# Rebalanced MLP tail: last-layer parts spread over both PE halves, with a 64-column padded W_top3 and a new completion order

A Trainium2 kernel in raw Bass, reviewed for correctness before it was run.

## The reference

~~~python
import numpy as np
import jax
import jax.numpy as jnp
def _softmax(x, axis=-1):
    return jax.nn.softmax(x, axis=axis)
def _gelu(x):
    return jax.nn.gelu(x, approximate=True)
def _silu(x):
    return jax.nn.silu(x)
def _sigmoid(x):
    return jax.nn.sigmoid(x)
def _layernorm(x, axis=-1, eps=1e-05):
    m = jnp.mean(x, axis=axis, keepdims=True)
    v = jnp.var(x, axis=axis, keepdims=True)
    return (x - m) / jnp.sqrt(v + eps)
def _scatter_add(tgt, idx, src, axis=0):
    return tgt.at[idx].add(src)
def _segment_sum(src, seg, n):
    return jax.ops.segment_sum(src, seg, n)
kernel_name = 'mk_dlrm_tower_d1_rec_r8_22454a'
def setup_inputs(seed: int=0):
    np.random.seed(seed)
    _w = jnp.asarray
    def _rec_inputs():
        import jax
        import jax.numpy as jnp
        _tk = jax.random.key(seed)
        dense_ctx = jax.random.normal(jax.random.fold_in(_tk, 190), (1024, 16), jnp.float32)
        ids = jnp.stack([jax.random.randint(jax.random.fold_in(_tk, 200 + f), (1024,), 0, v, jnp.int32) for f, v in enumerate([12500, 125000, 12500, 12500, 1000, 1250, 1250, 1250, 125000, 1250, 1250, 1250, 1000, 1000, 12500, 1000, 1000, 125000, 1000, 1000, 12500, 12500, 1250, 1250, 1000, 12500, 125000, 12500, 12500, 1000, 1000, 125000])], axis=1)
        tbl_0 = 0.05 * jax.random.normal(jax.random.fold_in(_tk, 500 + 0), (12500, 16), jnp.float32)
        tbl_1 = 0.05 * jax.random.normal(jax.random.fold_in(_tk, 500 + 1), (125000, 16), jnp.float32)
        tbl_2 = 0.05 * jax.random.normal(jax.random.fold_in(_tk, 500 + 2), (12500, 16), jnp.float32)
        tbl_3 = 0.05 * jax.random.normal(jax.random.fold_in(_tk, 500 + 3), (12500, 16), jnp.float32)
        tbl_4 = 0.05 * jax.random.normal(jax.random.fold_in(_tk, 500 + 4), (1000, 16), jnp.float32)
        tbl_5 = 0.05 * jax.random.normal(jax.random.fold_in(_tk, 500 + 5), (1250, 16), jnp.float32)
        tbl_6 = 0.05 * jax.random.normal(jax.random.fold_in(_tk, 500 + 6), (1250, 16), jnp.float32)
        tbl_7 = 0.05 * jax.random.normal(jax.random.fold_in(_tk, 500 + 7), (1250, 16), jnp.float32)
        tbl_8 = 0.05 * jax.random.normal(jax.random.fold_in(_tk, 500 + 8), (125000, 16), jnp.float32)
        tbl_9 = 0.05 * jax.random.normal(jax.random.fold_in(_tk, 500 + 9), (1250, 16), jnp.float32)
        tbl_10 = 0.05 * jax.random.normal(jax.random.fold_in(_tk, 500 + 10), (1250, 16), jnp.float32)
        tbl_11 = 0.05 * jax.random.normal(jax.random.fold_in(_tk, 500 + 11), (1250, 16), jnp.float32)
        tbl_12 = 0.05 * jax.random.normal(jax.random.fold_in(_tk, 500 + 12), (1000, 16), jnp.float32)
        tbl_13 = 0.05 * jax.random.normal(jax.random.fold_in(_tk, 500 + 13), (1000, 16), jnp.float32)
        tbl_14 = 0.05 * jax.random.normal(jax.random.fold_in(_tk, 500 + 14), (12500, 16), jnp.float32)
        tbl_15 = 0.05 * jax.random.normal(jax.random.fold_in(_tk, 500 + 15), (1000, 16), jnp.float32)
        tbl_16 = 0.05 * jax.random.normal(jax.random.fold_in(_tk, 500 + 16), (1000, 16), jnp.float32)
        tbl_17 = 0.05 * jax.random.normal(jax.random.fold_in(_tk, 500 + 17), (125000, 16), jnp.float32)
        tbl_18 = 0.05 * jax.random.normal(jax.random.fold_in(_tk, 500 + 18), (1000, 16), jnp.float32)
        tbl_19 = 0.05 * jax.random.normal(jax.random.fold_in(_tk, 500 + 19), (1000, 16), jnp.float32)
        tbl_20 = 0.05 * jax.random.normal(jax.random.fold_in(_tk, 500 + 20), (12500, 16), jnp.float32)
        tbl_21 = 0.05 * jax.random.normal(jax.random.fold_in(_tk, 500 + 21), (12500, 16), jnp.float32)
        tbl_22 = 0.05 * jax.random.normal(jax.random.fold_in(_tk, 500 + 22), (1250, 16), jnp.float32)
        tbl_23 = 0.05 * jax.random.normal(jax.random.fold_in(_tk, 500 + 23), (1250, 16), jnp.float32)
        tbl_24 = 0.05 * jax.random.normal(jax.random.fold_in(_tk, 500 + 24), (1000, 16), jnp.float32)
        tbl_25 = 0.05 * jax.random.normal(jax.random.fold_in(_tk, 500 + 25), (12500, 16), jnp.float32)
        tbl_26 = 0.05 * jax.random.normal(jax.random.fold_in(_tk, 500 + 26), (125000, 16), jnp.float32)
        tbl_27 = 0.05 * jax.random.normal(jax.random.fold_in(_tk, 500 + 27), (12500, 16), jnp.float32)
        tbl_28 = 0.05 * jax.random.normal(jax.random.fold_in(_tk, 500 + 28), (12500, 16), jnp.float32)
        tbl_29 = 0.05 * jax.random.normal(jax.random.fold_in(_tk, 500 + 29), (1000, 16), jnp.float32)
        tbl_30 = 0.05 * jax.random.normal(jax.random.fold_in(_tk, 500 + 30), (1000, 16), jnp.float32)
        tbl_31 = 0.05 * jax.random.normal(jax.random.fold_in(_tk, 500 + 31), (125000, 16), jnp.float32)
        _rk = jax.random.fold_in(_tk, 7)
        W_top1 = 0.0693375 * jax.random.normal(jax.random.fold_in(_tk, 801), (208, 512), jnp.float32)
        W_top2 = 0.0441942 * jax.random.normal(jax.random.fold_in(_tk, 802), (512, 256), jnp.float32)
        W_top3 = 0.0625 * jax.random.normal(jax.random.fold_in(_tk, 803), (256, 1), jnp.float32)
        b_top1 = jnp.zeros((512,), jnp.float32)
        b_top2 = jnp.zeros((256,), jnp.float32)
        return (dense_ctx, ids, tbl_0, tbl_1, tbl_2, tbl_3, tbl_4, tbl_5, tbl_6, tbl_7, tbl_8, tbl_9, tbl_10, tbl_11, tbl_12, tbl_13, tbl_14, tbl_15, tbl_16, tbl_17, tbl_18, tbl_19, tbl_20, tbl_21, tbl_22, tbl_23, tbl_24, tbl_25, tbl_26, tbl_27, tbl_28, tbl_29, tbl_30, tbl_31, W_top1, b_top1, W_top2, b_top2, W_top3)
    dense_ctx, ids, tbl_0, tbl_1, tbl_2, tbl_3, tbl_4, tbl_5, tbl_6, tbl_7, tbl_8, tbl_9, tbl_10, tbl_11, tbl_12, tbl_13, tbl_14, tbl_15, tbl_16, tbl_17, tbl_18, tbl_19, tbl_20, tbl_21, tbl_22, tbl_23, tbl_24, tbl_25, tbl_26, tbl_27, tbl_28, tbl_29, tbl_30, tbl_31, W_top1, b_top1, W_top2, b_top2, W_top3 = _rec_inputs()
    def _L0_rec_setup():
        import jax, jax.numpy as jnp
        import numpy as np
        B, M, D = (2048, 32, 16)
        LAYERS = [64, 64, 64]
        key = jax.random.key(seed)
        ks = jax.random.split(key, 4)
        inp = {'embeddings': jax.random.normal(ks[0], (B, M, D), dtype=jnp.float32)}
        hk_1 = M
        for i, hk in enumerate(LAYERS):
            scale = (2.0 / (M * hk_1 + hk)) ** 0.5
            inp[f'W{i}'] = jax.random.normal(ks[i + 1], (M, hk_1, hk), dtype=jnp.float32) * scale
            hk_1 = hk
        return inp
    _L0_rec_all = _L0_rec_setup()
    _L0_rec_in = {k: v for k, v in _L0_rec_all.items() if k in ('W0', 'W1', 'W2')}
    del _L0_rec_all
    return {'dense_ctx': dense_ctx, 'ids': ids, 'tbl_0': tbl_0, 'tbl_1': tbl_1, 'tbl_2': tbl_2, 'tbl_3': tbl_3, 'tbl_4': tbl_4, 'tbl_5': tbl_5, 'tbl_6': tbl_6, 'tbl_7': tbl_7, 'tbl_8': tbl_8, 'tbl_9': tbl_9, 'tbl_10': tbl_10, 'tbl_11': tbl_11, 'tbl_12': tbl_12, 'tbl_13': tbl_13, 'tbl_14': tbl_14, 'tbl_15': tbl_15, 'tbl_16': tbl_16, 'tbl_17': tbl_17, 'tbl_18': tbl_18, 'tbl_19': tbl_19, 'tbl_20': tbl_20, 'tbl_21': tbl_21, 'tbl_22': tbl_22, 'tbl_23': tbl_23, 'tbl_24': tbl_24, 'tbl_25': tbl_25, 'tbl_26': tbl_26, 'tbl_27': tbl_27, 'tbl_28': tbl_28, 'tbl_29': tbl_29, 'tbl_30': tbl_30, 'tbl_31': tbl_31, 'W_top1': W_top1, 'b_top1': b_top1, 'W_top2': W_top2, 'b_top2': b_top2, 'W_top3': W_top3, 'L0_rec_W0': _L0_rec_in['W0'], 'L0_rec_W1': _L0_rec_in['W1'], 'L0_rec_W2': _L0_rec_in['W2']}
def reference(dense_ctx, ids, tbl_0, tbl_1, tbl_2, tbl_3, tbl_4, tbl_5, tbl_6, tbl_7, tbl_8, tbl_9, tbl_10, tbl_11, tbl_12, tbl_13, tbl_14, tbl_15, tbl_16, tbl_17, tbl_18, tbl_19, tbl_20, tbl_21, tbl_22, tbl_23, tbl_24, tbl_25, tbl_26, tbl_27, tbl_28, tbl_29, tbl_30, tbl_31, W_top1, b_top1, W_top2, b_top2, W_top3, L0_rec_W0, L0_rec_W1, L0_rec_W2):
    import jax
    import jax.numpy as jnp
    def _L0_rec_ref(embeddings, W0, W1, W2):
        import jax, jax.numpy as jnp
        import numpy as np
        B, M, D = (2048, 32, 16)
        LAYERS = [64, 64, 64]
        x0 = embeddings
        xk = x0
        outs = []
        for W in (W0, W1, W2):
            xk = jax.nn.relu(jnp.einsum('bmd,bhd,mhk->bkd', x0, xk, W))
            outs.append(jnp.sum(xk, axis=2))
        return jnp.concatenate(outs, axis=1)
    e = jnp.stack([tbl_0[ids[:, 0]], tbl_1[ids[:, 1]], tbl_2[ids[:, 2]], tbl_3[ids[:, 3]], tbl_4[ids[:, 4]], tbl_5[ids[:, 5]], tbl_6[ids[:, 6]], tbl_7[ids[:, 7]], tbl_8[ids[:, 8]], tbl_9[ids[:, 9]], tbl_10[ids[:, 10]], tbl_11[ids[:, 11]], tbl_12[ids[:, 12]], tbl_13[ids[:, 13]], tbl_14[ids[:, 14]], tbl_15[ids[:, 15]], tbl_16[ids[:, 16]], tbl_17[ids[:, 17]], tbl_18[ids[:, 18]], tbl_19[ids[:, 19]], tbl_20[ids[:, 20]], tbl_21[ids[:, 21]], tbl_22[ids[:, 22]], tbl_23[ids[:, 23]], tbl_24[ids[:, 24]], tbl_25[ids[:, 25]], tbl_26[ids[:, 26]], tbl_27[ids[:, 27]], tbl_28[ids[:, 28]], tbl_29[ids[:, 29]], tbl_30[ids[:, 30]], tbl_31[ids[:, 31]]], axis=1)
    z = _L0_rec_ref(e, L0_rec_W0, L0_rec_W1, L0_rec_W2)
    z = z.reshape(z.shape[0], -1)
    h = jnp.concatenate([z, dense_ctx], axis=1)
    h = jnp.maximum(h @ W_top1 + b_top1, 0.0)
    h = jnp.maximum(h @ W_top2 + b_top2, 0.0)
    y = h @ W_top3
    return y
_drawn_inputs = setup_inputs
def setup_inputs(seed=0):
    import zlib
    import numpy as np
    out = dict(_drawn_inputs(seed))
    spreads = {'b_top1': (0.0, 2.0), 'b_top2': (0.0, 0.8)}
    factors = {'tbl_0': 8.0,
     'tbl_1': 8.0,
     'tbl_2': 8.0,
     'tbl_3': 8.0,
     'tbl_4': 8.0,
     'tbl_5': 8.0,
     'tbl_6': 8.0,
     'tbl_7': 8.0,
     'tbl_8': 8.0,
     'tbl_9': 8.0,
     'tbl_10': 8.0,
     'tbl_11': 8.0,
     'tbl_12': 8.0,
     'tbl_13': 8.0,
     'tbl_14': 8.0,
     'tbl_15': 8.0,
     'tbl_16': 8.0,
     'tbl_17': 8.0,
     'tbl_18': 8.0,
     'tbl_19': 8.0,
     'tbl_20': 8.0,
     'tbl_21': 8.0,
     'tbl_22': 8.0,
     'tbl_23': 8.0,
     'tbl_24': 8.0,
     'tbl_25': 8.0,
     'tbl_26': 8.0,
     'tbl_27': 8.0,
     'tbl_28': 8.0,
     'tbl_29': 8.0,
     'tbl_30': 8.0,
     'tbl_31': 8.0,
     'L0_rec_W0': 3.465,
     'L0_rec_W1': 8.0,
     'L0_rec_W2': 8.0,
     'dense_ctx': 7.3}
    for name, (base, spread) in spreads.items():
        noise = np.random.default_rng([zlib.crc32(name.encode()), seed]).standard_normal(out[name].shape)
        drawn = base * np.exp(spread * noise) if base else spread * noise
        out[name] = jnp.asarray(drawn.astype(out[name].dtype))
    for name, factor in factors.items():
        out[name] = (out[name] * factor).astype(out[name].dtype)
    return out
~~~

## The kernel before

This version passed the check below.

~~~python
from contextlib import ExitStack
import concourse.bass as bass
from concourse import mybir
F32 = mybir.dt.float32
I32 = mybir.dt.int32
ALU = mybir.AluOpType
ACT = mybir.ActivationFunctionType
AX_X = mybir.AxisListType.X
P = 128
BATCH = 1024
FIELDS = 32
DIM = 16
HK = 64
LAYERS = 3
THREADS = 2
ROWS = 32
COLS = ROWS * DIM
UNITS = BATCH // (THREADS * ROWS)
TILES = BATCH // P
STEPS = FIELDS // 2
B_GATHER = P // FIELDS
GATHERS = ROWS // B_GATHER
Q = P // FIELDS
Q_APART = STEPS // 2
KEPT = 2 * FIELDS + Q_APART
BLOCK = 4
BLOCKS = STEPS // BLOCK
FIRST_STEP = {1: 0, 2: 2 * BLOCK}
DOUBLES = STEPS // 2
AHEAD = 2
SUM_TILES = 4
L0_STEPS = SUM_TILES + 1
DVE_RING = 10
WARM_UP = 16
UNIT_SLOTS = 2 * STEPS + L0_STEPS
DELTA = 18
L2_SLOT = STEPS + L0_STEPS
LEAD = 5
SPLIT_BEGIN, SPLIT_PACE, SPLIT_L2 = DELTA - 15.5, 0.66, DELTA - 4
H1, H2 = 512, 256
REST = HK + DIM
MLP_CHUNKS = ((0, 512), (512, 384), (896, 128))
MLP_PARTS = [(layer, j) for layer, width in ((1, H1), (2, H2)) for j in range(width // HK)] + [(3, 0)]
MLP_STEPS = {1: 2, 2: H1 // P, 3: H2 // P}
MLP_LOADS = 16 * 6
def begin(c, j):
    return DELTA * c + UNIT_SLOTS * j
def split(c, j, layer):
    return (c, j) == (0, 0) and layer < 2
def sum_slot(c, j):
    if j < 0:
        return (-6, SPLIT_BEGIN + 4)[c]
    return begin(c, j) + (4 if j > 0 else (20, 10)[c])
def l0_slot(c, j):
    if j < 0:
        return (-L0_STEPS, SPLIT_L2 - 1.1)[c]
    return begin(c, j) + (26 if (c, j) == (0, 0) else STEPS)
def evac0_slot(c, j):
    if j < 0:
        return (-0.2, begin(1, 0) - 0.2)[c]
    return begin(c, j) + (32 if (c, j) == (0, 0) else 29)
def step_slot(c, j, layer, i):
    at = begin(c, j)
    if split(c, j, layer):
        return at + SPLIT_BEGIN + SPLIT_PACE * i
    if (c, j, layer) == (0, 0, 2):
        return at + SPLIT_L2 + i + (L0_STEPS if i >= 10 else 0)
    return at + (layer - 1) * L2_SLOT + i
def pool_doubles(c, j, layer):
    if j == 0 and layer == 1:
        return ()
    if j + AHEAD >= UNITS:
        return {1: (3, 6), 2: (3, 7)}[layer]
    return {1: (6,), 2: ((3, 7), (5,))[c]}[layer]
def by_pool(c, j, layer, i):
    return i // 2 in pool_doubles(c, j, layer)
def dve_positions(c, j, layer):
    return [i for i in range(STEPS) if not by_pool(c, j, layer, i)]
def dve_before(c, j, layer, i=0):
    whole = sum(len(dve_positions(c, n, l)) for n in range(j) for l in (1, 2))
    if layer == 2:
        whole += len(dve_positions(c, j, 1))
    return whole + sum(n < i for n in dve_positions(c, j, layer))
def pool_before(c, j, layer, i=0):
    whole = sum(len(pool_doubles(c, n, l)) for n in range(j) for l in (1, 2))
    if layer == 2:
        whole += len(pool_doubles(c, j, 1))
    return whole + sum(2 * d < i for d in pool_doubles(c, j, layer))
def dve_groups(c, j, layer):
    return [(i, 2) for i in range(0, STEPS, 2) if not by_pool(c, j, layer, i)]
def mlp_plan():
    first = [begin(c, UNITS - 1) + STEPS for c in range(THREADS)]
    last = [begin(c, UNITS) for c in range(THREADS)]
    layer1, layer2 = range(H1 // HK), range(H1 // HK, (H1 + H2) // HK)
    end = len(MLP_PARTS) - 1
    runs = [(0, first[0], [(0, i) for i in layer1[0:2]]),
            (1, first[1], [(0, i) for i in layer1[2:4]]),
            (0, last[0], [(0, i) for i in layer1[4:8]] + [(0, i) for i in layer2[0:2]]),
            (0, last[1], [(0, layer2[2])] + [(1, i) for i in layer1[0::2]] + [(2, i) for i in layer1[0::2]]
             + [(1, i) for i in layer2[0::2]] + [(0, end)] + [(2, i) for i in layer2[0::2]] + [(1, end), (2, end)]),
            (1, last[1], [(0, layer2[3])] + [(1, i) for i in layer1[1::2]] + [(2, i) for i in layer1[1::2]]
             + [(1, i) for i in layer2[1::2]] + [(2, i) for i in layer2[1::2]])]
    plan = []
    for half, at, parts in runs:
        for n, i in parts:
            steps = MLP_STEPS[MLP_PARTS[i][0]]
            one = MLP_CHUNKS[n][1] / COLS
            plan.append((at, one, half, n, i))
            at += steps * one
    return sorted(plan)
def mlp_done_order():
    ends = [(at + one * (MLP_STEPS[MLP_PARTS[i][0]] - 1), at, n, i, half) for at, one, half, n, i in mlp_plan()]
    return [(end + 1.2, n, i, half) for end, at, n, i, half in sorted(ends)]
def in_order(works):
    return [work[1:] for work in sorted(works, key=lambda work: work[0])]
def units():
    return [(c, j) for j in range(UNITS) for c in range(THREADS)]
def pe_order():
    works = []
    for c, j in [(c, -1) for c in range(THREADS)] + units():
        at = begin(c, j)
        if j >= 0:
            works += [(step_slot(c, j, layer, i), "step", c, j, layer, i) for layer in (1, 2) for i in range(STEPS)]
        if j + 1 < UNITS:
            works.append((sum_slot(c, j) + 0.5, "sums", c, j + 1, 0, 0))
            works += [(l0_slot(c, j) + i, "layer0", c, j + 1, 0, i) for i in range(L0_STEPS)]
    for number, (at, one, half, n, i) in enumerate(mlp_plan()):
        works += [(at + one * k, "mlp", number, half, n, i, k) for k in range(MLP_STEPS[MLP_PARTS[i][0]])]
    return in_order(works)
def z_slot(layer, tile):
    j = 2 * tile + 1
    return {0: evac0_slot(1, j - 1) + 4, 1: begin(1, j) + STEPS + 5, 2: begin(1, j + 1) + 2}[layer]
def act_order():
    works = []
    for c, j in [(c, -1) for c in range(THREADS)] + units():
        at = begin(c, j)
        if j >= 0:
            works.append((SPLIT_L2 - 1.1 if (c, j) == (0, 0) else at + STEPS, "finish", 1, c, j))
            works.append((at + UNIT_SLOTS, "finish", 2, c, j))
        if j + 1 < UNITS:
            works.append((sum_slot(c, j) + 1.5, "squares", 0, c, j + 1))
            works.append((evac0_slot(c, j), "finish", 0, c, j + 1))
    works += [(z_slot(layer, tile) + 1, "place", layer, tile, 0) for layer in range(LAYERS) for tile in range(TILES)]
    works += [(at, "mlp", half, n, i) for at, n, i, half in mlp_done_order()]
    return in_order(works)
def dve_order():
    works = []
    for c, j in units():
        at = begin(c, j)
        works += [(step_slot(c, j, 1, i) - LEAD, "product", c, j, 1, i, width) for i, width in dve_groups(c, j, 1)]
        earliest = SPLIT_L2 - 2 if (c, j) == (0, 0) else at + STEPS + 2.5
        works += [(max(step_slot(c, j, 2, i) - LEAD, earliest + i / 100), "product", c, j, 2, i, width)
                  for i, width in dve_groups(c, j, 2)]
    works += [(z_slot(layer, tile), "sum", layer, tile, 0, 0, 0) for layer in range(LAYERS) for tile in range(TILES)]
    return in_order(works)
def pool_order():
    works = []
    for c, j in units():
        at = begin(c, j)
        works += [(at + 2 * d - 5, "product", c, j, 1, d) for d in pool_doubles(c, j, 1)]
        works += [(max(step_slot(c, j, 2, 2 * d) - 5, SPLIT_L2 + 1 if (c, j) == (0, 0) else at + 20), "product", c, j, 2, d)
                  for d in pool_doubles(c, j, 2)]
        if j + AHEAD < UNITS:
            first, pace = ((SPLIT_L2 + 2, 1.6), (SPLIT_L2 + 14, 1.9))[c] if j == 0 else (at - 3, 3.7)
            works += [(first + pace * e, "gather", c, j + AHEAD, 0, e) for e in range(GATHERS)]
    return in_order(works)
def sp_order():
    works = []
    for c, j in units():
        at = begin(c, j)
        if j + 1 < UNITS:
            works.append((at + 22, "block", c, j + 1, 2))
            works.append((at + 26, "block", c, j + 1, 3))
        if j + 2 < UNITS:
            works.append((at + 28, "stage", c, j + 2, 0))
            works.append((at + 30, "block", c, j + 2, 0))
            works.append((at + 34, "block", c, j + 2, 1))
    works.append((begin(0, UNITS - 1) + 1, "mlp", 0, 0, 0))
    return in_order(works)
def cin_tower(nc, dense_ctx, ids, base, table, w_top1, b_top1, w_top2, b_top2, w_top3,
              w0_ab, w0_ba, w0_diag, in_pair, of_field, w1, w2, ident, out):
    with ExitStack() as ctx:
        def sb(name, shape, dt=F32):
            return ctx.enter_context(nc.sbuf_tensor(name, shape, dt))
        def psum(name, shape):
            return ctx.enter_context(nc.psum_tensor(name, shape, F32))
        def sem(name):
            return ctx.enter_context(nc.semaphore(name))
        def sems(name):
            return [sem(f"{name}{c}") for c in range(THREADS)]
        x0_rows = nc.dram_tensor("x0_rows", (THREADS * UNITS * KEPT, COLS), F32, kind="Internal").ap()
        x0_wide = sb("x0_wide", [P, THREADS, 6, BLOCK * COLS])
        dve_ring = sb("dve_ring", [P, THREADS, DVE_RING, COLS])
        pool_ring = sb("pool_ring", [P, THREADS, 2, COLS])
        gathered = sb("gathered", [P, THREADS, 2, GATHERS * DIM])
        pair_squares = sb("pair_squares", [P, THREADS, SUM_TILES, COLS])
        own_squares = sb("own_squares", [P, THREADS, COLS])
        x_sb = sb("x_sb", [P, 2, THREADS, COLS])
        layer_out = sb("layer_out", [P, LAYERS, 2, COLS])
        z_half = sb("z_half", [P, LAYERS, 2, ROWS])
        features = sb("features", [P, 2, BATCH])
        w0_sb = sb("w0_sb", [P, SUM_TILES, HK])
        w0d_sb = sb("w0d_sb", [P, HK])
        in_pair_sb = sb("in_pair_sb", [P, P])
        w_sb = [sb(f"w_sb{l}", [P, STEPS, HK]) for l in (1, 2)]
        ident_sb = sb("ident_sb", [P, P])
        idx = sb("idx", [P, THREADS * UNITS, GATHERS], I32)
        base_sb = sb("base_sb", [P, GATHERS], I32)
        acc = [psum(f"acc{i}", [P, COLS]) for i in range(2)]
        sums_ps = psum("sums_ps", [P, 2, COLS])
        x_ps = psum("x_ps", [P, 4, COLS])
        BANK = {(2, 0): 0, (1, 1): 1, (2, 1): 2, (1, 0): 3}
        w0b_sb = pool_ring[:, 0, 0, 0:SUM_TILES * HK].rearrange("p (t k) -> p t k", k=HK)
        of_field_sb = pool_ring[:, 0, 1, :].rearrange("p (t n) -> p t n", n=P)
        dense = pool_ring[:, 1, 0, 0:TILES * DIM].rearrange("p (t f) -> p t f", f=DIM)
        free0 = x0_wide[:, 0, 0:2, :].rearrange("p a n -> p (a n)")
        taken = [0]
        def mlp(n, rows=P):
            taken[0] += n
            return free0[0:rows, taken[0] - n:taken[0]]
        wt1 = mlp(2 * H1).rearrange("p (c j) -> p c j", c=2)
        wt2 = mlp(H1 // P * H2).rearrange("p (c j) -> p c j", j=H2)
        wt3 = mlp(H2 // P)
        b1 = mlp(H1 // HK)
        b2 = mlp(H2 // HK)
        y_sb = mlp(BATCH, 1)
        h1 = x0_wide[:, 1, 0:2, :].rearrange("p a (c n) -> p (a c) n", n=BATCH)
        h2 = pair_squares[:, 0].rearrange("p (c s) n -> p c (s n)", c=H2 // P)
        mlp_banks = [sums_ps[:, 0, :], sums_ps[:, 1, :], x_ps[:, BANK[1, 0], :], x_ps[:, BANK[2, 0], :]]
        mlp_starts = [(n, i) for _, _, _, n, i in mlp_plan()]
        mlp_ends = [(n, i) for _, n, i, _ in mlp_done_order()]
        def mlp_bank(n, i):
            return mlp_banks[mlp_starts.index((n, i)) % len(mlp_banks)]
        def mlp_count(n, i):
            return mlp_ends.index((n, i)) + 1
        weights = sem("weights")
        weights_b = sem("weights_b")
        step_weights = sem("step_weights")
        w0_added = sem("w0_added")
        w0_halved = sem("w0_halved")
        w0_summed = sem("w0_summed")
        idx_loaded = sem("idx_loaded")
        idx_made = sem("idx_made")
        rows_gathered = [sems(f"rows_gathered{h}_") for h in range(2)]
        x0_staged = sems("x0_staged")
        near_loaded = sems("near_loaded")
        x0_loaded = [sems(f"x0_loaded{i}_") for i in range(6)]
        sums_made = sem("sums_made")
        squares_made = sem("squares_made")
        dve_made = sems("dve_made")
        dve_used = sems("dve_used")
        pool_made = sems("pool_made")
        pool_used = sems("pool_used")
        layer0_done = sems("layer0_done")
        x_ps_made = {l: sems(f"x_ps_made{l}_") for l in (1, 2)}
        x_sb_made = {l: sems(f"x_sb_made{l}_") for l in (1, 2)}
        out_made = [sems(f"out_made{l}_") for l in range(LAYERS)]
        z_half_made = [sem(f"z_half_made{l}") for l in range(LAYERS)]
        z_made = [sem(f"z_made{l}") for l in range(LAYERS)]
        dense_loaded = sem("dense_loaded")
        mlp_loaded = sem("mlp_loaded")
        dense_turned = sem("dense_turned")
        dense_made = sem("dense_made")
        mlp_done = sem("mlp_done")
        hidden_made = sem("hidden_made")
        y_written = sem("y_written")
        def block_slot(j, block):
            return 2 * (j % 2) + block if block < 2 else 2 + block
        def block_loads(j, block):
            return 16 * (j + 1 if block >= 2 else j // 2 + 1)
        def wait_block(eng, c, j, block):
            eng.wait_ge(x0_loaded[block_slot(j, block)][c], block_loads(j, block))
        def wait_first_step(eng, c, j):
            eng.wait_ge(near_loaded[c], 16 * (j + 1))
        def wait_layer(eng, layer, c, j):
            if layer == 0:
                eng.wait_ge(layer0_done[c], j + 1)
            elif by_pool(c, j, layer, STEPS - 1):
                eng.wait_ge(pool_used[c], pool_before(c, j, layer, STEPS))
            else:
                eng.wait_ge(dve_used[c], dve_before(c, j, layer, STEPS))
        def step_at(layer, i):
            return (FIRST_STEP[layer] + i) % STEPS
        def x0_step(c, j, layer, i, width=1):
            t = step_at(layer, i)
            return x0_wide[:, c, block_slot(j, t // BLOCK), (t % BLOCK) * COLS:(t % BLOCK + width) * COLS]
        def sum_number(c, j):
            return THREADS * j + c
        def sum_banks(c, j):
            if (c, j) == (1, 0):
                return BANK[1, 1]
            return BANK[2, 0] if c == 0 and j != 1 else BANK[2, 1]
        def out_half(c):
            return slice(c * HK, (c + 1) * HK)
        def made_in(c, j, layer):
            if split(c, j, layer):
                first, second = slice(0, COLS // 2), slice(COLS // 2, COLS)
                return [(first, acc[0][out_half(0), first]), (second, acc[1][out_half(1), second])]
            return [(slice(0, COLS), acc[j % 2][out_half(c), :])]
        block = ctx.enter_context(nc.Block())
        @block.sync
        def _(sp):
            def rows_of(c, j):
                return x0_rows[(THREADS * j + c) * KEPT:(THREADS * j + c + 1) * KEPT, :]
            def stage(c, j):
                sp.wait_ge(rows_gathered[j % 2][c], 16 * GATHERS * (j // 2 + 1))
                rows, wide = rows_of(c, j), GATHERS * DIM
                sp.dma_start(bass.AP(rows.tensor, rows.offset, [[wide, P], [FIELDS * COLS, 2], [1, wide]]),
                             gathered[:, c, j % 2, :].unsqueeze(1).broadcast_to([P, 2, wide])).then_inc(x0_staged[c], 16)
                again = Q_APART * B_GATHER
                sp.dma_start(bass.AP(rows.tensor, rows.offset + 2 * FIELDS * COLS, [[wide, again], [1, wide]]),
                             gathered[0:again, c, j % 2, :]).then_inc(x0_staged[c], 16)
            def load_steps(c, j, t, n, done):
                rows = rows_of(c, j)
                src = bass.AP(rows.tensor, rows.offset + t * COLS,
                              [[COLS, FIELDS], [Q_APART * COLS, Q], [1, n * COLS]])
                sp.dma_start(x0_step(c, j, 1, t, n), src).then_inc(done, 16)
            def load_first_step(c, j):
                load_steps(c, j, 0, 1, near_loaded[c])
            def load_block(c, j, blk):
                first = 1 if blk == 0 else 0
                load_steps(c, j, blk * BLOCK + first, BLOCK - first, x0_loaded[block_slot(j, blk)][c])
            def block_read(c, j, blk):
                last = (BLOCK * blk - FIRST_STEP[2]) % STEPS + BLOCK
                sp.wait_ge(dve_made[c], dve_before(c, j, 2, last))
                if pool_before(c, j, 2, last):
                    sp.wait_ge(pool_made[c], pool_before(c, j, 2, last))
            sp.dma_start(idx[:], ids).then_inc(idx_loaded, 16)
            sp.dma_start(base_sb[:], base).then_inc(idx_loaded, 16)
            sp.dma_start(dense, dense_ctx.rearrange("(t p) f -> p t f", p=P)).then_inc(dense_loaded, 16)
            sp.dma_start(ident_sb[:], ident).then_inc(weights, 16)
            sp.dma_start(w0_sb[:], w0_ab).then_inc(weights_b, 16)
            sp.dma_start(w0b_sb, w0_ba).then_inc(weights_b, 16)
            sp.dma_start(of_field_sb, of_field).then_inc(weights, 16)
            sp.dma_start(w0d_sb[:], w0_diag).then_inc(weights, 16)
            sp.dma_start(in_pair_sb[:], in_pair).then_inc(weights, 16)
            sp.dma_start(w_sb[0][:], w1).then_inc(step_weights, 16)
            sp.dma_start(w_sb[1][:], w2).then_inc(step_weights, 16)
            stage(0, 0)
            sp.wait_ge(x0_staged[0], 32)
            load_first_step(0, 0)
            load_block(0, 0, 0)
            load_block(0, 0, 1)
            stage(1, 0)
            load_block(0, 0, 2)
            sp.wait_ge(x0_staged[1], 32)
            load_first_step(1, 0)
            load_block(0, 0, 3)
            load_block(1, 0, 0)
            load_block(1, 0, 1)
            stage(0, 1)
            load_block(1, 0, 2)
            sp.wait_ge(x0_staged[0], 64)
            load_first_step(0, 1)
            load_block(1, 0, 3)
            load_block(0, 1, 0)
            load_block(0, 1, 1)
            stage(1, 1)
            sp.wait_ge(x0_staged[1], 64)
            load_first_step(1, 1)
            load_block(1, 1, 0)
            load_block(1, 1, 1)
            for work, c, j, blk in in_order_of_sp:
                if work == "stage":
                    stage(c, j)
                elif work == "block":
                    if blk < 2:
                        block_read(c, j - 2, blk)
                        if blk == 0:
                            sp.wait_ge(x0_staged[c], 32 * (j + 1))
                            load_first_step(c, j)
                    else:
                        block_read(c, j - 1, blk)
                    load_block(c, j, blk)
                else:
                    block_read(0, UNITS - 2, 1)
                    sp.dma_start(wt1[:, 0, :], w_top1[0:P, :]).then_inc(mlp_loaded, 16)
                    sp.dma_start(wt1[0:REST, 1, :], w_top1[P:, :]).then_inc(mlp_loaded, 16)
                    sp.dma_start(wt2, w_top2.rearrange("(c p) j -> p c j", p=P)).then_inc(mlp_loaded, 16)
                    sp.dma_start(wt3, w_top3).then_inc(mlp_loaded, 16)
                    sp.dma_start(b1, b_top1).then_inc(mlp_loaded, 16)
                    sp.dma_start(b2, b_top2).then_inc(mlp_loaded, 16)
            for n, (first, rows) in enumerate(MLP_CHUNKS):
                sp.wait_ge(hidden_made, mlp_count(n, len(MLP_PARTS) - 1))
                sp.dma_start(out[first:first + rows, :].rearrange("n a -> a n"),
                             y_sb[:, first:first + rows]).then_inc(y_written, 16)
            sp.wait_ge(y_written, 16 * len(MLP_CHUNKS))
        @block.gpsimd
        def _(pool):
            def gather(c, j, e):
                if e == 0 and j >= 2:
                    pool.wait_ge(x0_staged[c], 32 * (j - 1))
                unit = THREADS * j + c
                pool.indirect_dma_start(
                    gathered[:, c, j % 2, e * DIM:(e + 1) * DIM], None, table,
                    bass.IndirectOffsetOnAxis(ap=idx[:, unit, e:e + 1], axis=0)).then_inc(rows_gathered[j % 2][c], 16)
            def product(c, j, layer, d):
                if d == pool_doubles(c, j, layer)[0]:
                    pool.wait_ge(x_sb_made[layer][c], 2 * (j + 1))
                if layer == 1:
                    wait_block(pool, c, j, 2 * d // BLOCK)
                n = pool_before(c, j, layer, 2 * d)
                if n:
                    pool.wait_ge(pool_used[c], n)
                nc.gpsimd.tensor_tensor(
                    pool_ring[:, c], x0_step(c, j, layer, 2 * d, 2).rearrange("p (s n) -> p s n", n=COLS),
                    x_sb[:, layer - 1, c, :].unsqueeze(1).broadcast_to([P, 2, COLS]),
                    ALU.mult).then_inc(pool_made[c], 1)
            pool.wait_ge(idx_loaded, 32)
            nc.gpsimd.tensor_tensor(idx[:, 0, :], idx[:, 0, :], base_sb[:], ALU.add).then_inc(idx_made, 1)
            pool.wait_ge(idx_made, 1)
            for e in range(GATHERS):
                gather(0, 0, e)
            rest = base_sb[:].unsqueeze(1).broadcast_to([P, THREADS * UNITS - 1, GATHERS])
            nc.gpsimd.tensor_tensor(idx[:, 1:, :], idx[:, 1:, :], rest, ALU.add).then_inc(idx_made, 1)
            pool.wait_ge(idx_made, 2)
            for c, j in ((1, 0), (0, 1), (1, 1)):
                for e in range(GATHERS):
                    gather(c, j, e)
            pool.wait_ge(w0_summed, 1)
            for work, c, j, layer, i in in_order_of_pool:
                if work == "gather":
                    gather(c, j, i)
                else:
                    product(c, j, layer, i)
        @block.scalar
        def _(act):
            def squares(c, j):
                n = sum_number(c, j)
                act.wait_ge(sums_made, 4 * (n + 1))
                bank = sum_banks(c, j)
                nc.scalar.activation(pair_squares[:, c, 0:2, :], x_ps[:, bank:bank + 2, :],
                                     ACT.Square).then_inc(squares_made, 1)
                nc.scalar.activation(pair_squares[:, c, 2:4, :], sums_ps[:], ACT.Square).then_inc(squares_made, 1)
                wait_first_step(act, c, j)
                nc.scalar.activation(own_squares[:, c, :], x0_step(c, j, 1, 0), ACT.Square,
                                     scale=Q ** -0.5).then_inc(squares_made, 1)
            def finish(layer, c, j):
                h, tile = j % 2, j // 2
                wait_layer(act, layer, c, j)
                if layer == 0 and c == 0 and j > 0:
                    act.wait_ge(squares_made, 3 * sum_number(1, j) + 1)
                if layer == 0 and c == 1 and 0 < j < UNITS - 1:
                    act.wait_ge(squares_made, 3 * sum_number(0, j + 1) + 1)
                if layer == 1 and j < UNITS - 1 and (c, j) != (0, 0):
                    act.wait_ge(squares_made, 3 * sum_number(c, j + 1) + 1)
                if layer < 2:
                    for half in range(2):
                        for cols, part in made_in(c, j, layer):
                            done = nc.scalar.activation(x_ps[out_half(half), BANK[layer + 1, c], cols], part, ACT.Relu)
                        done.then_inc(x_ps_made[layer + 1][c], 1)
                if tile > 0:
                    act.wait_ge(z_half_made[layer], tile)
                for cols, part in made_in(c, j, layer):
                    done = nc.scalar.activation(layer_out[out_half(c), layer, h, cols], part, ACT.Relu)
                done.then_inc(out_made[layer][c], 1)
                if layer < 2:
                    act.wait_ge(out_made[layer][c], j + 1)
                    for half in range(2):
                        nc.scalar.copy(x_sb[out_half(half), layer, c, :],
                                       layer_out[out_half(c), layer, h, :]).then_inc(x_sb_made[layer + 1][c], 1)
            def place(layer, tile):
                act.wait_ge(z_half_made[layer], tile + 1)
                rows = slice(HK, P) if layer == 1 else slice(0, HK)
                to = features[rows, layer // 2, tile * P:(tile + 1) * P].rearrange("k (h c r) -> k h c r", h=2, c=2)
                for c in range(THREADS):
                    nc.scalar.copy(to[:, :, c, :], z_half[out_half(c), layer, :, :]).then_inc(z_made[layer], 1)
            def hidden(half, n, i):
                (layer, j), (first, rows) = MLP_PARTS[i], MLP_CHUNKS[n]
                act.wait_ge(mlp_done, mlp_count(n, i))
                bank = mlp_bank(n, i)
                if layer == 3:
                    nc.scalar.copy(y_sb[:, first:first + rows], bank[0:1, 0:rows]).then_inc(hidden_made, 1)
                else:
                    bias, dst = ((b1, h1), (b2, h2))[layer - 1]
                    nc.scalar.activation(dst[out_half(j % 2), j // 2, first:first + rows], bank[out_half(half), 0:rows],
                                         ACT.Relu, bias=bias[out_half(half), j:j + 1]).then_inc(hidden_made, 1)
            act.wait_ge(w0_added, 1)
            nc.scalar.mul(w0_sb[:], w0_sb[:], 0.5).then_inc(w0_halved, 1)
            act.wait_ge(dense_turned, 1)
            for h in range(2):
                nc.scalar.copy(features[HK:REST, 1, h * COLS:(h + 1) * COLS], sums_ps[0:DIM, h, :]).then_inc(dense_made, 1)
            for work, *at in in_order_of_act:
                if work == "squares":
                    squares(*at[1:])
                elif work == "finish":
                    finish(*at)
                elif work == "place":
                    place(*at[:2])
                else:
                    hidden(*at)
        @block.vector
        def _(dve):
            def product(c, j, layer, i, width):
                if i == dve_groups(c, j, layer)[0][0]:
                    dve.wait_ge(x_ps_made[layer][c], 2 * (j + 1))
                if layer == 1 and (i % BLOCK == 0 or by_pool(c, j, layer, i - 1)):
                    wait_block(dve, c, j, i // BLOCK)
                    if i == 0:
                        wait_first_step(dve, c, j)
                n = dve_before(c, j, layer, i)
                if n + width > DVE_RING:
                    dve.wait_ge(dve_used[c], n + width - DVE_RING)
                slot = n % DVE_RING
                nc.vector.tensor_tensor(
                    dve_ring[:, c, slot:slot + width, :],
                    x0_step(c, j, layer, i, width).rearrange("p (s n) -> p s n", n=COLS),
                    x_ps[:, BANK[layer, c], :].unsqueeze(1).broadcast_to([P, width, COLS]),
                    ALU.mult).then_inc(dve_made[c], width)
            def sum_over_d(layer, tile):
                for c in range(THREADS):
                    dve.wait_ge(out_made[layer][c], 2 * tile + 2)
                if tile > 0:
                    dve.wait_ge(z_made[layer], 2 * tile)
                nc.vector.tensor_reduce(z_half[:, layer].rearrange("p h r -> p (h r)"),
                                        layer_out[:, layer].rearrange("p h (r d) -> p (h r) d", d=DIM),
                                        AX_X, ALU.add).then_inc(z_half_made[layer], 1)
            dve.wait_ge(weights_b, 32)
            nc.vector.tensor_tensor(w0_sb[:], w0_sb[:], w0b_sb, ALU.add).then_inc(w0_added, 1)
            dve.wait_ge(dense_made, 2)
            dve.wait_ge(w0_summed, 1)
            nc.vector.tensor_tensor(w0d_sb[:], w0d_sb[:], sums_ps[:, 0, 0:HK], ALU.subtract).then_inc(w0_added, 1)
            for work, c, j, layer, i, width in in_order_of_dve:
                if work == "product":
                    product(c, j, layer, i, width)
                else:
                    sum_over_d(c, j)
        @block.tensor
        def _(pe):
            def sums(c, j):
                n = sum_number(c, j)
                wait_first_step(pe, c, j)
                if n:
                    pe.wait_ge(squares_made, 3 * n)
                if c == 0 and j > 1:
                    pe.wait_ge(dve_made[0], dve_before(0, j - 1, 1))
                    pe.wait_ge(dve_made[1], dve_before(1, j - 2, 2))
                if c == 1 and j > 0 or (c, j) == (0, 1):
                    pe.wait_ge(dve_made[0], dve_before(0, j - 1, 2))
                    if j > 1:
                        pe.wait_ge(dve_made[1], dve_before(1, j - 1, 1))
                bank = sum_banks(c, j)
                for q in range(SUM_TILES):
                    to = x_ps[:, bank + q, :] if q < 2 else sums_ps[:, q - 2, :]
                    rows = slice(q * FIELDS, (q + 1) * FIELDS)
                    nc.tensor.matmul(to, in_pair_sb[rows, :], x0_step(c, j, 1, 0)[rows, :],
                                     start=True, stop=True).then_inc(sums_made, 1)
            def accumulate(c, j, layer, w, x, first, last):
                for cols, part in made_in(c, j, layer):
                    done = nc.tensor.matmul(part, w, x[:, cols], start=first, stop=last)
                return done
            def layer0(c, j, i):
                if i == 0:
                    if j > 1:
                        pe.wait_ge(out_made[2][c], j - 1)
                    if (c, j) == (1, 1):
                        pe.wait_ge(out_made[1][0], 1)
                    pe.wait_ge(squares_made, 3 * sum_number(c, j) + 1)
                if i >= 2:
                    pe.wait_ge(squares_made, 3 * sum_number(c, j) + (2 if i < SUM_TILES else 3))
                if i < SUM_TILES:
                    accumulate(c, j, 0, w0_sb[:, i, :], pair_squares[:, c, i, :], i == 0, False)
                else:
                    accumulate(c, j, 0, w0d_sb[:], own_squares[:, c, :], False, True).then_inc(layer0_done[c], 1)
            def step(c, j, layer, i):
                if i == 0:
                    pe.wait_ge(out_made[layer - 1][c], j + 1)
                if (c, j, layer, i) == (0, 0, 1, 0):
                    pe.wait_ge(step_weights, 32)
                w = w_sb[layer - 1][:, step_at(layer, i), :]
                first, last = i == 0, i == STEPS - 1
                if by_pool(c, j, layer, i):
                    if i % 2 == 0:
                        pe.wait_ge(pool_made[c], pool_before(c, j, layer, i) + 1)
                    done = accumulate(c, j, layer, w, pool_ring[:, c, i % 2, :], first, last)
                    if i % 2:
                        done.then_inc(pool_used[c], 1)
                else:
                    at, width = [group for group in dve_groups(c, j, layer) if group[0] <= i][-1]
                    n = dve_before(c, j, layer, at)
                    if i == at:
                        pe.wait_ge(dve_made[c], n + width)
                    done = accumulate(c, j, layer, w, dve_ring[:, c, n % DVE_RING + i - at, :], first, last)
                    if i == at + width - 1:
                        done.then_inc(dve_used[c], width)
            def mlp_step(number, half, n, i, k):
                (layer, j), (first, rows) = MLP_PARTS[i], MLP_CHUNKS[n]
                cols, w_cols = slice(first, first + rows), slice(j * HK, (j + 1) * HK)
                bank = mlp_bank(n, i)[out_half(half), 0:rows]
                if number == 0 and k == 0:
                    pe.wait_ge(mlp_loaded, MLP_LOADS)
                    pe.wait_ge(squares_made, 3 * THREADS * UNITS)
                    pe.wait_ge(dve_made[1], dve_before(1, UNITS - 2, 2, STEPS))
                    pe.wait_ge(pool_made[1], pool_before(1, UNITS - 2, 2, STEPS))
                    pe.wait_ge(dve_made[0], dve_before(0, UNITS - 1, 2))
                if number == len(mlp_banks) - 1 and k == 0:
                    pe.wait_ge(dve_made[0], dve_before(0, UNITS - 1, 2, STEPS))
                if number >= len(mlp_banks) and k == 0:
                    pe.wait_ge(hidden_made, mlp_count(*mlp_starts[number - len(mlp_banks)]))
                if layer == 1:
                    if k == 0:
                        for l in range(LAYERS):
                            pe.wait_ge(z_made[l], 2 * (first + rows) // P)
                    rows_in = slice(0, REST if k else P)
                    w, x = wt1[rows_in, k, w_cols], features[rows_in, k, cols]
                elif layer == 2:
                    for before in (2 * k, 2 * k + 1):
                        pe.wait_ge(hidden_made, mlp_count(n, MLP_PARTS.index((1, before))))
                    w, x = wt2[:, k, w_cols], h1[:, k, cols]
                else:
                    for before in (2 * k, 2 * k + 1):
                        pe.wait_ge(hidden_made, mlp_count(n, MLP_PARTS.index((2, before))))
                    w, x, bank = wt3[:, k:k + 1], h2[:, k, cols], bank[0:1, :]
                done = nc.tensor.matmul(bank, w, x, start=(k == 0), stop=(k == MLP_STEPS[layer] - 1))
                if k == MLP_STEPS[layer] - 1:
                    done.then_inc(mlp_done, 1)
            pe.wait_ge(dense_loaded, 16)
            pe.wait_ge(weights, 16 * 4)
            for t in range(TILES):
                last = nc.tensor.matmul(sums_ps[0:DIM, t // 4, t % 4 * P:(t % 4 + 1) * P],
                                        dense[:, t, :], ident_sb[:], start=True, stop=True)
            last.then_inc(dense_turned, 1)
            pe.wait_ge(w0_halved, 1)
            pe.wait_ge(dense_made, 2)
            for t in range(SUM_TILES):
                last = nc.tensor.matmul(sums_ps[:, 0, 0:HK], of_field_sb[:, t, :], w0_sb[:, t, :],
                                        start=(t == 0), stop=(t == SUM_TILES - 1))
            last.then_inc(w0_summed, 1)
            pe.wait_ge(rows_gathered[0][0], 16 * GATHERS)
            for _ in range(WARM_UP):
                nc.tensor.matmul(acc[1][:, 0:P], ident_sb[:], ident_sb[:], start=True, stop=True)
            pe.wait_ge(w0_added, 2)
            for work, *at in in_order_of_pe:
                if work == "sums":
                    sums(*at[:2])
                elif work == "layer0":
                    layer0(at[0], at[1], at[3])
                elif work == "step":
                    step(*at)
                else:
                    mlp_step(*at)
in_order_of_pe, in_order_of_act, in_order_of_dve = pe_order(), act_order(), dve_order()
in_order_of_pool, in_order_of_sp = pool_order(), sp_order()
def kernel(**inputs):
    import numpy as np
    import concourse.bacc as bacc
    from concourse.bass_utils import run_bass_kernel_spmd
    w0 = np.asarray(inputs["L0_rec_W0"])
    p, step = np.meshgrid(np.arange(P), np.arange(STEPS), indexing="ij")
    field_at = (p // Q + step + Q_APART * (p % Q)) % FIELDS
    field = field_at[:, 0]
    a, b = np.triu_indices(FIELDS, 1)
    slot = np.arange(len(a))
    arrays = {"w0_diag": w0[field, field], "ident": np.eye(P, dtype=np.float32)}
    for name, values in (("w0_ab", w0[a, b]), ("w0_ba", w0[b, a])):
        tiles = np.zeros((P, SUM_TILES, HK), np.float32)
        tiles[slot % P, slot // P] = values
        arrays[name] = tiles
    arrays["of_field"] = np.zeros((P, SUM_TILES, P), np.float32)
    arrays["of_field"][slot % P, slot // P] = (a[:, None] == field) | (b[:, None] == field)
    arrays["in_pair"] = np.concatenate([arrays["of_field"][:, q, q * FIELDS:(q + 1) * FIELDS].T for q in range(Q)])
    for name in ("b_top1", "b_top2"):
        arrays[name] = np.tile(np.asarray(inputs[name]).reshape(-1, HK).T, (2, 1))
    arrays["W_top3"] = np.asarray(inputs["W_top3"]).reshape(-1, P).T
    for name in ["dense_ctx", "W_top1", "W_top2"]:
        arrays[name] = np.asarray(inputs[name])
    tables = [np.asarray(inputs[f"tbl_{f}"]) for f in range(FIELDS)]
    arrays["table"] = np.concatenate(tables)
    starts = np.concatenate([[0], np.cumsum([len(rows) for rows in tables])[:-1]]).astype(np.int32)
    arrays["base"] = np.repeat(np.repeat(starts, B_GATHER)[:, None], GATHERS, axis=1)
    ids = np.asarray(inputs["ids"]).reshape(THREADS * UNITS, B_GATHER, GATHERS, FIELDS)
    arrays["ids"] = ids.transpose(3, 1, 0, 2).reshape(P, THREADS * UNITS, GATHERS)
    for layer in (1, 2):
        arrays[f"w{layer}"] = np.asarray(inputs[f"L0_rec_W{layer}"])[field_at, p % HK]
    nc = bacc.Bacc("TRN2", target_bir_lowering=False, num_devices=1)
    ap, feed = {}, {}
    for name, value in arrays.items():
        feed[f"in_{name}"] = np.ascontiguousarray(value)
        ap[name] = nc.dram_tensor(f"in_{name}", value.shape, mybir.dt.from_np(value.dtype), kind="ExternalInput").ap()
    out = nc.dram_tensor("out_y", (BATCH, 1), F32, kind="ExternalOutput").ap()
    cin_tower(nc, ap["dense_ctx"], ap["ids"], ap["base"], ap["table"], ap["W_top1"], ap["b_top1"],
              ap["W_top2"], ap["b_top2"], ap["W_top3"], ap["w0_ab"], ap["w0_ba"], ap["w0_diag"], ap["in_pair"], ap["of_field"],
              ap["w1"], ap["w2"], ap["ident"], out)
    result = run_bass_kernel_spmd(nc, [feed], core_ids=[0])
    return result.results[0]["out_y"]
~~~

## The change

The change shortens the tail of the top MLP by moving the first chunk's output-layer part from the half-0 run to the half-1 run, so both 64-column halves of the PE array share the closing work. `W_top3` is zero-padded to 64 columns, so an output-layer part has the same shape as every other part and can land on either half; ScalarE then reads row 0 of that half. `mlp_plan` delays an output-layer part until the layer-2 parts of its chunk are scheduled to end. `mlp_done_order` now breaks ties by plan order, as the PE program does.

~~~diff
--- before.py
+++ after.py
@@ -95,23 +95,26 @@
     end = len(MLP_PARTS) - 1
     runs = [(0, first[0], [(0, i) for i in layer1[0:2]]),
             (1, first[1], [(0, i) for i in layer1[2:4]]),
             (0, last[0], [(0, i) for i in layer1[4:8]] + [(0, i) for i in layer2[0:2]]),
+            (1, last[1], [(0, layer2[3])] + [(1, i) for i in layer1[1::2]] + [(2, i) for i in layer1[1::2]]
+             + [(1, i) for i in layer2[1::2]] + [(0, end)] + [(2, i) for i in layer2[1::2]]),
             (0, last[1], [(0, layer2[2])] + [(1, i) for i in layer1[0::2]] + [(2, i) for i in layer1[0::2]]
-             + [(1, i) for i in layer2[0::2]] + [(0, end)] + [(2, i) for i in layer2[0::2]] + [(1, end), (2, end)]),
-            (1, last[1], [(0, layer2[3])] + [(1, i) for i in layer1[1::2]] + [(2, i) for i in layer1[1::2]]
-             + [(1, i) for i in layer2[1::2]] + [(2, i) for i in layer2[1::2]])]
-    plan = []
+             + [(1, i) for i in layer2[0::2]] + [(2, i) for i in layer2[0::2]] + [(1, end), (2, end)])]
+    plan, until = [], {}
     for half, at, parts in runs:
         for n, i in parts:
             steps = MLP_STEPS[MLP_PARTS[i][0]]
             one = MLP_CHUNKS[n][1] / COLS
+            if i == end:
+                at = max([at] + [until[n, before] for before in layer2 if (n, before) in until])
             plan.append((at, one, half, n, i))
             at += steps * one
+            until[n, i] = at
     return sorted(plan)
 def mlp_done_order():
-    ends = [(at + one * (MLP_STEPS[MLP_PARTS[i][0]] - 1), at, n, i, half) for at, one, half, n, i in mlp_plan()]
-    return [(end + 1.2, n, i, half) for end, at, n, i, half in sorted(ends)]
+    ends = [(at + one * (MLP_STEPS[MLP_PARTS[i][0]] - 1), n, i, half) for at, one, half, n, i in mlp_plan()]
+    return [(end + 1.2, n, i, half) for end, n, i, half in sorted(ends, key=lambda part: part[0])]
 def in_order(works):
     return [work[1:] for work in sorted(works, key=lambda work: work[0])]
 def units():
     return [(c, j) for j in range(UNITS) for c in range(THREADS)]
@@ -219,9 +222,9 @@
             taken[0] += n
             return free0[0:rows, taken[0] - n:taken[0]]
         wt1 = mlp(2 * H1).rearrange("p (c j) -> p c j", c=2)
         wt2 = mlp(H1 // P * H2).rearrange("p (c j) -> p c j", j=H2)
-        wt3 = mlp(H2 // P)
+        wt3 = mlp(H2 // P * HK).rearrange("p (c k) -> p c k", k=HK)
         b1 = mlp(H1 // HK)
         b2 = mlp(H2 // HK)
         y_sb = mlp(BATCH, 1)
         h1 = x0_wide[:, 1, 0:2, :].rearrange("p a (c n) -> p (a c) n", n=BATCH)
@@ -469,9 +472,9 @@
                 (layer, j), (first, rows) = MLP_PARTS[i], MLP_CHUNKS[n]
                 act.wait_ge(mlp_done, mlp_count(n, i))
                 bank = mlp_bank(n, i)
                 if layer == 3:
-                    nc.scalar.copy(y_sb[:, first:first + rows], bank[0:1, 0:rows]).then_inc(hidden_made, 1)
+                    nc.scalar.copy(y_sb[:, first:first + rows], bank[half * HK:half * HK + 1, 0:rows]).then_inc(hidden_made, 1)
                 else:
                     bias, dst = ((b1, h1), (b2, h2))[layer - 1]
                     nc.scalar.activation(dst[out_half(j % 2), j // 2, first:first + rows], bank[out_half(half), 0:rows],
                                          ACT.Relu, bias=bias[out_half(half), j:j + 1]).then_inc(hidden_made, 1)
@@ -609,9 +612,9 @@
                     w, x = wt2[:, k, w_cols], h1[:, k, cols]
                 else:
                     for before in (2 * k, 2 * k + 1):
                         pe.wait_ge(hidden_made, mlp_count(n, MLP_PARTS.index((2, before))))
-                    w, x, bank = wt3[:, k:k + 1], h2[:, k, cols], bank[0:1, :]
+                    w, x = wt3[:, k, :], h2[:, k, cols]
                 done = nc.tensor.matmul(bank, w, x, start=(k == 0), stop=(k == MLP_STEPS[layer] - 1))
                 if k == MLP_STEPS[layer] - 1:
                     done.then_inc(mlp_done, 1)
             pe.wait_ge(dense_loaded, 16)
@@ -660,9 +663,10 @@
     arrays["of_field"][slot % P, slot // P] = (a[:, None] == field) | (b[:, None] == field)
     arrays["in_pair"] = np.concatenate([arrays["of_field"][:, q, q * FIELDS:(q + 1) * FIELDS].T for q in range(Q)])
     for name in ("b_top1", "b_top2"):
         arrays[name] = np.tile(np.asarray(inputs[name]).reshape(-1, HK).T, (2, 1))
-    arrays["W_top3"] = np.asarray(inputs["W_top3"]).reshape(-1, P).T
+    arrays["W_top3"] = np.zeros((P, H2 // P, HK), np.float32)
+    arrays["W_top3"][:, :, 0] = np.asarray(inputs["W_top3"]).reshape(-1, P).T
     for name in ["dense_ctx", "W_top1", "W_top2"]:
         arrays[name] = np.asarray(inputs[name])
     tables = [np.asarray(inputs[f"tbl_{f}"]) for f in range(FIELDS)]
     arrays["table"] = np.concatenate(tables)
~~~

## The check

The check is the build for the chip, then a run in the instruction-level simulator with its race detector on. The run must end, and the outputs must be finite and agree with the reference within bounds. The ways it can end:

A. it passes
B. a data race: two accesses to the same memory (SBUF, PSUM or DRAM) that nothing orders, a PSUM bank conflict among them
C. a semaphore race: a wait that different increments can meet, or an increment or clear that is not ordered with a wait and can change what the wait sees
D. deadlock or hang: instructions wait on each other for ever, whether the build finds the cycle, the simulator stops, or the run times out
E. NaN or inf turns up in an output or on the way
F. wrong values: finite, but they differ from the reference by more than the check allows
G. a read of memory that was never written or still holds another tile's data, or an access out of bounds
H. the build refuses the kernel: no space, an operand or instruction that the hardware rules do not allow, or a check of the builder such as low-precision accumulation
I. the chip stops the program with an error

## The review, before the run

**Plan and completion order (least trusted place).** `mlp_done` and `hidden_made` are plain counters, so the PE order of last steps, `mlp_ends` and the ACT order must agree exactly.

The runs start at 571, 589, 592, 610 and 610. Plan numbers 0 to 31 are as before. The new tail is:
- 32: (2,8) at 628, half 0
- 33: (0,12) at 628, half 1
- 34: (2,10) at 629
- 35: (2,9) at 630
- 36: (1,12) at 630
- 37: (2,11) at 631
- 38: (2,12) at 632, because `until[2,11]` is 632

That makes 39 parts, 13 per chunk, with none missing or doubled.

The last steps fall at 628.75, 629, 629.75, 630.75, 630.75, 631.75 and 632.25. Numbers 35 and 36 tie at 630.75. PE sorts stably on `at + one * k` with parts inserted in plan order, so (2,9) precedes (1,12). `sorted(ends, key=lambda part: part[0])` is stable over the same plan, and ACT keeps that order. The old key would have put (1,12) first, so the new key is needed and correct. All times are multiples of 0.25, hence exact.

**Deadlock.** Every wait must name a part whose last step is earlier in PE order.
- (0,12) at 628/629 needs parts 8 to 11 of chunk 0, which end by 613.
- (1,12) at 630/630.75 needs (1,8) to (1,11), which end by 627.25.
- (2,12) at 632 needs (2,8) and (2,9), ended by 630.75. At 632.25 it needs (2,10) and (2,11), ended by 631.75.
- `until` lacks (0,10) when (0,12) is placed, because its run comes later in the list. (0,10) ends by 614, so nothing is lost.
- Non-MLP ACT work ends at slot 613 (`place` for layer 2, tile 7), ahead of every moved part.

**PSUM banks.** Part N uses bank N % 4 and waits with `pe.wait_ge(hidden_made, mlp_count(*mlp_starts[number - len(mlp_banks)]))`.
- 36 waits for 32 (ended 628.75), 37 for 33 (629) and 38 for 34 (629.75).
- Each bank therefore has one open group at a time, and `start=(k == 0)` clears no other group's bits.
- ACT never reads a bank that PE is writing. The guards against the CIN stage at numbers 0 and 3 cover the same parts as before.

**Output layer shapes.** `wt3[:, k, :]` is [128, 64], `h2[:, k, cols]` is [128, rows], and `bank` is a 64-partition half. This is the shape layer 2 already uses. Only column 0 is nonzero, so the result is row 0 of the half. ACT reads `bank[half * HK:half * HK + 1, 0:rows]`, partition 0 or 64, and writes partition 0 of `y_sb`. Shifting partitions between halves is already done by `finish` and `hidden`. The zero columns multiply finite values, and their rows are never read.

**W_top3 layout.** `reshape(-1, P).T` is (128, 2) and fills `[:, :, 0]`. Hidden unit 128c + p matches `h2[p, c]`. The DMA is [128, 2, 64] on both sides, and the load count stays six, equal to `MLP_LOADS` at 96.

**SBUF space.** `free0` has 4096 columns. The takings are 1024 + 1024 + 128 + 8 + 4 + 1024 = 3212. `wt3`, the biases and `y_sb` still lie in thread 0's slot 1 (columns 2048 to 4095), last used by unit 14. `block_read(0, UNITS - 2, 1)` waits for both DVE and Pool before the loads. ACT's `y_sb` writes follow through `mlp_loaded` and `mlp_done`.

**Output DMA.** SP waits for counts 34, 37 and 39 in chunk order. Each DMA reads columns disjoint from those ACT still writes. `y_written` is awaited for all three.

**Semaphores.** Only PE raises `mlp_done` and only ACT raises `hidden_made`, each in program order.

**Numerics.** The same 256 products per output are summed in fp32, in the same two K passes.

Chances: A 95%, B 1%, C 0.5%, D 1%, E 0.3%, F 1%, G 0.4%, H 0.6%, I 0.2%.

Forecast: A

## The result

The version passed the check. It also gave the right result on a Trainium2 chip.

## An earlier try

An earlier version of this change deadlocked:

~~~text
DeadlockException: Deadlock detected!
simulate(): machine quiescent with 15 timeline(s) still parked — deadlock:
  core 0 I-2619: parked on SemWait { wait: SyncWait { sync_type: semaphore, id: 164, ant_name: Some("mlp_done"), wait_mode: sem_ge_imm, wait_value: Some(30), wait_reg: None }, receive_overhead_ns: 8 }
  core 0 I-2621: parked on DeviceAcquire { device: Engine { engine: Activation, component: WAIT_STAGE }, role: OTHER, parts: DeviceParts { mask: 65535, mode: 0 } }
  core 0 I-2623: parked on DeviceAcquire { device: Engine { engine: Activation, component: WAIT_STAGE }, role: OTHER, parts: DeviceParts { mask: 65535, mode: 0 } }
  core 0 I-2625: parked on DeviceAcquire { device: Engine { engine: Activation, component: WAIT_STAGE }, role: OTHER, parts: DeviceParts { mask: 65535, mode: 0 } }
  core 0 I-2627: parked on DeviceAcquire { device: Engine { engine: Activation, component: WAIT_STAGE }, role: OTHER, parts: DeviceParts { mask: 65535, mode: 0 } }
  core 0 I-2629: parked on DeviceAcquire { device: Engine { engine: Activation, component: WAIT_STAGE }, role: OTHER, parts: DeviceParts { mask: 65535, mode: 0 } }
[cut]
~~~

From that version to this one:

~~~diff
--- before.py
+++ after.py
@@ -96,21 +96,24 @@
     runs = [(0, first[0], [(0, i) for i in layer1[0:2]]),
             (1, first[1], [(0, i) for i in layer1[2:4]]),
             (0, last[0], [(0, i) for i in layer1[4:8]] + [(0, i) for i in layer2[0:2]]),
+            (1, last[1], [(0, layer2[3])] + [(1, i) for i in layer1[1::2]] + [(2, i) for i in layer1[1::2]]
+             + [(1, i) for i in layer2[1::2]] + [(0, end)] + [(2, i) for i in layer2[1::2]]),
             (0, last[1], [(0, layer2[2])] + [(1, i) for i in layer1[0::2]] + [(2, i) for i in layer1[0::2]]
-             + [(1, i) for i in layer2[0::2]] + [(2, i) for i in layer2[0::2]] + [(1, end)]),
-            (1, last[1], [(0, layer2[3])] + [(1, i) for i in layer1[1::2]] + [(0, end)] + [(2, i) for i in layer1[1::2]]
-             + [(1, i) for i in layer2[1::2]] + [(2, i) for i in layer2[1::2]] + [(2, end)])]
-    plan = []
+             + [(1, i) for i in layer2[0::2]] + [(2, i) for i in layer2[0::2]] + [(1, end), (2, end)])]
+    plan, until = [], {}
     for half, at, parts in runs:
         for n, i in parts:
             steps = MLP_STEPS[MLP_PARTS[i][0]]
             one = MLP_CHUNKS[n][1] / COLS
+            if i == end:
+                at = max([at] + [until[n, before] for before in layer2 if (n, before) in until])
             plan.append((at, one, half, n, i))
             at += steps * one
+            until[n, i] = at
     return sorted(plan)
 def mlp_done_order():
-    ends = [(at + one * (MLP_STEPS[MLP_PARTS[i][0]] - 1), at, n, i, half) for at, one, half, n, i in mlp_plan()]
-    return [(end + 1.2, n, i, half) for end, at, n, i, half in sorted(ends)]
+    ends = [(at + one * (MLP_STEPS[MLP_PARTS[i][0]] - 1), n, i, half) for at, one, half, n, i in mlp_plan()]
+    return [(end + 1.2, n, i, half) for end, n, i, half in sorted(ends, key=lambda part: part[0])]
 def in_order(works):
     return [work[1:] for work in sorted(works, key=lambda work: work[0])]
 def units():
~~~

## Which parts matter

Each of these was run through the same check:

- the change without its part at lines 108 to 113 (from `plan.append((at, one, half, n, i))`) of the kernel before: failed with a data race ("PsumBankConflict: PSUM bank conflict (core 0): Activation READ(sums_ps) and the earlier PE WRITE(sums_ps) both use PSUM bank 2, partitions 0-31, and nothing orders them: the earlier instruction is PE instruction #1457 and engine Activation is only synchronized with PE instructions through #1456. Two engines may not access one 2048-byte PSUM bank within the same 32-partition quadrant at the same time, reads included and whether or not their bytes overlap (here partitions 0-63 on PE and 0-0 on Activation): the bank is one single-ported RAM per partition an")
- the change without its part at lines 473 to 473 (from `nc.scalar.copy(y_sb[:, first:first + rows], bank[0:1, 0:rows]).then_in`) of the kernel before: gave wrong values ("output 0 (1024, 1): relative error 5.392e-01 (under 2e-2 is asked for); farthest at (65, 0): 52.49942398071289 for 2.8136324882507324")

## Why

**Completion order.** `mlp_done` is one plain counter, so ACT's `act.wait_ge(mlp_done, mlp_count(n, i))` means the right part only if `mlp_ends` lists last steps in PE order. Write (n, i) for chunk n, part i.

(2,9) starts at 630 with step 0.25 and (1,12) starts at 630 with step 0.75; both last steps fall at 630.75. The plan sorts (2,9) first and PE's sort is stable, so (2,9) finishes first. `sorted(ends, key=lambda part: part[0])` keeps that order and gives counts 36 and 37.

The old tuple compared n next and put (1,12) first. ACT would then read (1,12) once (2,9) had raised the counter to 36.

**The run without lines 108 to 113** shows this fault. (1,12) is plan number 36, so it uses `sums_ps[:, 0, :]`, and on half 0 ACT reads partition 0. The message names `sums_ps`, bank 2, partitions 0-63 against 0-0. No other output part fits: (0,12) and (2,12) use other banks.

The numbers agree too. Counted from one, PE issues 1463 matmuls:
- 28 before the schedule;
- 1024 steps plus 16 for the split;
- 160 layer-0 steps plus 5 for the split;
- 128 sums;
- 102 for the MLP.

Six follow (1,12)'s second matmul, which is therefore #1457, and (2,9)'s last is #1456.

That run removed the delay and the new key together. Worked out, (2,12) would then start at 631.5 and tie with (2,11) at 631.75, which either key resolves correctly. The key is therefore the needed half; neither half alone was run.

**Bank reuse.** Part N waits with `pe.wait_ge(hidden_made, mlp_count(*mlp_starts[number - len(mlp_banks)]))`. Part N-4 must therefore end earlier in PE order.

The earlier try broke this. It put (0,12) at 620 on half 1, pushing the four short chunk-2 parts there to 622–624, beside (1,8) on half 0. (1,8) became number 26, and its last step stood at 624.25. (1,9) became number 30, and its first step stood at 624.

In PE order (1,9)'s first step comes before (1,8)'s last. At that first step PE waits for `hidden_made` ≥ 30, which is (1,8)'s count. ACT, at (1,8), waits for `mlp_done` ≥ 30, which only (1,8)'s later last matmul raises. The message shows ACT parked on exactly that value. PE's side is not in the lines shown, so it is worked out from the code.

Now numbers 0 to 31 are as in the kernel that passed. Numbers 32 to 35 wait for (1,8) to (1,11), all ended by 627.25. Numbers 36 to 38 wait for parts ended by 629.75. The run that raced got as far as #1457, past the old deadlock, so the new run lists without lines 108 to 113 already clear it.

**Row of the result.** A padded part writes 64 partitions of its half, and ACT reads `bank[half * HK:half * HK + 1, 0:rows]`. (0,12) runs on half 1. Reading row 0 there takes what an earlier half-0 part left, finite and wrong. The run without that line gave relative error 5.392e-01, worst at row 65, which lies in chunk 0.

**Not settled.** The padding of `W_top3` left out alone, the delay alone and the key alone were not run. No timing is shown, so the speed-up is open.

## On a chip

A chip run of this version gave the right result, so its values are not in doubt for that run. The PSUM page says that two engines on one bank and quadrant collide only when their accesses overlap in time. One correct chip run therefore says less about ordering than the race detector does, and nothing shown gives the time saved.

## The review in hindsight

The forecast was right. The step that decided it was working out the 630.75 tie and concluding "The old key would have put (1,12) first, so the new key is needed and correct." The run without lines 108 to 113 raced on exactly that part's bank.

Reading `bank[half * HK:half * HK + 1, 0:rows]` as partition 0 or 64 was also borne out, by the run that gave wrong values without it.

There is one gap. The bank check writes out only numbers 36, 37 and 38, although the change also gives 32, 34 and 35 new parts and moves number 33, (0,12), to half 1. They are safe, since they wait for (1,8) to (1,11), ended by 627.25. The earlier try deadlocked on this very wait, at number 30, so every renumbered part deserved a line.

## What to carry to other kernels

When a schedule computed by sorting feeds several engines and they meet on a plain counter, check that every list breaks ties the same way; here one swapped pair became a PSUM bank conflict. When parts share a short ring of banks, check for each part that the part one ring earlier ends before it starts in the producer's program order. A part inserted early on one half can push short parts beside a long one on the other, so that the ring comes round before the long one ends and the program deadlocks. When an output may land on either half, move the read to the same half.
